# A change to a kernel

A Trainium2 kernel in raw Bass. Each change is traced through the code before it is run; then its result is given, and at the end why.

## The inputs

From the reference program:

~~~python
kernel_name = 'mk_decoder_preln_d1_seqx_r4_06ee3f'
~~~

The reference program's inputs, by name, type and shape:

~~~text
x: float32 [2, 1024, 256]
ctx_1024: float32 [2, 77, 256]
mask_BxS2_ik0: int32 [2, 77]
L0_attn_W_in: float32 [256, 4096]
L0_attn_b_in: float32 [4096]
L0_attn_W_out: float32 [1024, 256]
L0_attn_b_out: float32 [256]
L0_xattn_Wq: float32 [256, 256]
L0_xattn_bq: float32 [256]
L0_xattn_Wk: float32 [256, 256]
L0_xattn_bk: float32 [256]
L0_xattn_Wv: float32 [256, 256]
L0_xattn_bv: float32 [256]
L0_xattn_Wo: float32 [256, 256]
L0_xattn_bo: float32 [256]
L0_ffn_gate_w: float32 [8, 256]
L0_ffn_rms_w: float32 [256]
L0_ffn_W1: float32 [8, 704, 256]
L0_ffn_W2: float32 [8, 704, 256]
L0_ffn_W3: float32 [8, 256, 704]
~~~

## The kernel

This version passes the check below. Parts that the changes do not touch are left out, as marked.

~~~python
from contextlib import ExitStack
import concourse.bass as bass
from concourse import mybir
ALU = mybir.AluOpType
ACT = mybir.ActivationFunctionType
AX = mybir.AxisListType
F32 = mybir.dt.float32
F32R = mybir.dt.float32r
U32 = mybir.dt.uint32
P = 128
B, T, D = 2, 1024, 256
H, DH = 16, 64
DC = D // P
NT = B * T // P
SB = T // P
HALF = T // 2
G = B * H
PAIRS = G // 2
EPS_D, EPS_LN, EPS_RMS = 1e-4, 1e-5, 1e-6
XH, XD = 16, D // 16
KC = 77
HPB = 4
HPC = XH // DC
LOGITS = ((0, 0, 0, 6), (1, 0, 6, 2), (1, 2, 8, 4), (2, 0, 12, 4))
LBANKS = ((0, 0, 6), (1, 6, 6), (2, 12, 4))
E, DE = 8, 704
NC = -(-DE // P)
DEH = DE // 2
ET = 2 * NT + E
NEG = -1e9
C_ID, C_SEL, C_SCALE, C_ONE, C_LO, C_HM, C_IOTA, C_UNIT, C_W = 0, 128, 192, 193, 194, 195, 203, 211, 212
R_TRI, R_ONES, R_POS, R_TILE, R_STEP, R_EXCL, R_SIGN, R_TOK = 0, P, 2 * P, 3 * P, 3 * P + ET, 3 * P + ET + NT, 3 * P + ET + NT + 9 * E, 3 * P + ET + NT + 10 * E
R_W = R_TOK + NT
# ... lines 34 to 58 left out
def program(nc, x, ctx_t, mask, w_in, b_in, w_out, w_x, b_cols, rows_in, gate_w, w1, w2, w3, consts, r_consts, out):
    with ExitStack() as ctx:
        def sb(name, shape, dt=F32):
            return ctx.enter_context(nc.sbuf_tensor(name, shape, dt))
        def psum(name, shape, dt=F32):
            return ctx.enter_context(nc.psum_tensor(name, shape, dt))
        def sem(name):
            return ctx.enter_context(nc.semaphore(name))
        ps_s = psum("ps_s", [P, 2, T])
        ps_o = psum("ps_o", [P, T])
        ps_p = psum("ps_p", [P, T])
        h_t = nc.dram_tensor("h_t", [PAIRS, P, T], F32, kind="Internal").ap()
        y_rows = nc.dram_tensor("y_rows", [NT * P, D], F32, kind="Internal").ap()
        o_rows = nc.dram_tensor("o_rows", [ET * P, D], F32, kind="Internal").ap()
        cst = sb("cst", [P, C_W])
# ... lines 74 to 92 left out
        wts = sb("wts", [P, 2, SB, T])
# ... lines 94 to 99 left out
        w_x_sb = sb("w_x_sb", [P, 4, DC, D])
        ctx_sb = sb("ctx_sb", [P, DC, B * KC])
        b_qk_x = sb("b_qk_x", [P, 2 * DC])
        brow = sb("brow", [P, 4, D])
        mask_i = sb("mask_i", [P, B * KC], mybir.dt.int32)
        mask_f = sb("mask_f", [P, B, KC])
        k_raw = sb("k_raw", [P, B * DC, KC])
        k_blk = sb("k_blk", [P, B * DC, HPC, KC])
        v_x = sb("v_x", [KC, B, XH, XD + 1])
# ... lines 109 to 136 left out
        room_at = [0]
        def take(n):
            room_at[0] += n
            return room[:, room_at[0] - n:room_at[0]]
# ... lines 141 to 144 left out
        y_in = take(2 * D).rearrange("p (s d) -> p s d", s=2)
        y_tt = take(2 * D).rearrange("p (s c t) -> p s c t", s=2, c=DC)
        s_up = take(DE)
        h_sb = take(2 * DE).rearrange("p (s n) -> p s n", s=2)
        h_tt = take(2 * NC * P).rearrange("p (s n t) -> p s n t", s=2, n=NC)
        o_sb = take(2 * D).rearrange("p (s d) -> p s d", s=2)
        w_o = room[:, w_end:w_end + H // 2 * D].rearrange("p (q n) -> p q n", n=D)
        room_at[0] = w_end
        oh_lo = take(2 * NT * P).rearrange("p (r s) -> p r s", s=P)
        oh_hi = take(2 * NT * ET).rearrange("p (r e) -> p r e", e=ET)
        rc = take(R_W)
        a17 = take((NT + 1) * E).rearrange("p (n e) -> p n e", e=E)
        over = take(E * NT).rearrange("p (e n) -> p e n", e=E)
        nt_e = take(E)
        ex_t = take(9 * E).rearrange("p (k e) -> p k e", e=E)
        starts = take(9)
        st128 = take(E)
        past = take(ET * (E - 1)).rearrange("p (i e) -> p i e", e=E - 1)
        tab_f = take(2 * ET + 9)
        base = take(NT * E).rearrange("p (n e) -> p n e", e=E)
        pick = take(NT * E).rearrange("p (n e) -> p n e", e=E)
        slot_f = take(2 * NT)
        hl_f = take(4 * NT)
        o_tok = room[:, 0:2 * NT * D].rearrange("p (k n d) -> p k n d", k=2, n=NT)
        tab_i = sb("tab_i", [P, 2 * ET + 9], mybir.dt.int32)
        slot_i = sb("slot_i", [P, 2 * NT], U32)
        hl_i = sb("hl_i", [P, 4 * NT], U32)
        tok_i = sb("tok_i", [P, ET], U32)
        tok_now = sb("tok_now", [P, 2], U32)
        names = ("x_in", "c_in", "stats_ok", "aggr_ok", "std_ok", "rstd_ok", "xn_ok", "tr_ok", "xnt_ok",
                 "w_even", "w_odd", "qk_proj", "vg_proj", "norm_mm", "v_turned", "s_ready", "av_done",
# ... lines 176 to 179 left out
                 "x1_ok", "st_ok", "mv_ok", "xn2_ok", "xnt2_ok", "ptd_ok", "den_ok", "o_ok", "qt_ok", "ot_ok", "l_ok",
                 "lmax_ok", "x2_ok", "st2_ok", "mv2_ok", "xin_ok", "y_ok", "yt_ok", "gl_ok", "yr_out",
                 "pta_ok", "lr1", "r1_ok", "lr2", "r2_ok", "ms_ok", "lr3", "r3_ok", "exp_ok",
                 "x1b_ok", "sub_ok", "base_ok", "top_ok", "topi_ok", "topf_ok", "dlt_ok", "pe_ok", "pw_ok", "wf_ok",
                 "rc_in", "oh_ok", "a_ok", "rank_mm", "rt_ok", "tab_ok", "slot_ok", "hl_ok", "oh2_ok", "tok_mm", "tok_ok",
                 "e_in", "now_first", "now_even", "now_odd", "yg_even", "yg_odd", "yt2_mm", "ytt_ok", "ug_mm", "silu_ok", "hm_ok", "th_a", "th_b",
                 "hta_ok", "htd_ok", "w3_mm", "o_ok2", "os_even", "os_odd", "og0", "og1", "og2", "og3", "acc_ok", "sum_ok", "done")
        s = {n: sem(n) for n in names}
        S_ = type("Sems", (), s)
        ident = cst[:, C_ID:C_ID + P]
        xn = wts[:, 0, 0:4, :].rearrange("p a (b d) -> p (a b) d", d=D)
        block = ctx.enter_context(nc.Block())
        def rs_rows(par):
            return slice(64, 128) if par == 0 else slice(0, 64)
        def v_rows(par):
            return slice(0, 64) if par == 0 else slice(64, 128)
        @block.sync
        def _(sp):
            sp.dma_start(x_sb[:], x.rearrange("b (n p) d -> p (b n) d", p=P)).then_inc(S_.x_in, 16)
            sp.dma_start(cst[:], consts).then_inc(S_.c_in, 16)
            sp.dma_start(b_qk[:], b_in[0]).then_inc(S_.c_in, 16)
            sp.dma_start(b_vg[:], b_in[1]).then_inc(S_.c_in, 16)
            for c in range(DC):
                sp.dma_start(ctx_sb[:, c], ctx_t[c * P:(c + 1) * P]).then_inc(S_.c_in, 16)
            for k in range(4):
                sp.dma_start(w_x_sb[:, k], w_x[k].rearrange("(c p) n -> p c n", p=P)).then_inc(S_.c_in, 16)
            sp.dma_start(b_qk_x[:], b_cols).then_inc(S_.c_in, 16)
            for k in range(4):
                sp.dma_start(brow[:, k], rows_in[k:k + 1].partition_broadcast(P)).then_inc(S_.c_in, 16)
            sp.dma_start(mask_i[:], mask.partition_broadcast(P)).then_inc(S_.c_in, 16)
            sp.dma_start(gate_sb[:], gate_w.rearrange("(c p) e -> p c e", p=P)).then_inc(S_.c_in, 16)
            def load_head(col, par):
                src = w_in.rearrange("(c p) n -> p c n", p=P)[:, :, bass.ds(col, 4 * DH)]
                sp.dma_start(w_head[:, par], src).then_inc((S_.w_even, S_.w_odd)[par], 16)
            def store_pair(p):
                sp.wait_ge(S_.x_in, 16)
                sp.wait_ge(S_.h_ok, 2 * p + 2)
                sp.dma_start(h_t[bass.ds(p, 1)].rearrange("a p t -> p (a t)"), h_pair[:]).then_inc(S_.h_out, 16)
            load_head(0, 0)
            load_head(4 * DH, 1)
            for par in range(2):
                sp.wait_ge(S_.vg_proj, par + 1)
                load_head((2 + par) * 4 * DH, par)
            for b in range(B):
                p0 = b * H // 2
                with sp.Fori(max(p0, 2), p0 + H // 2) as p:
                    for par in range(2):
# ... lines 227 to 234 left out
            def load_tile(i):
                src = h_t.rearrange("(b q) p t -> b p q t", b=B)[bass.ds((i >> 3) & 1, 1), :, :, bass.ds((i & 7) * P, P)]
                sp.dma_start(h_tile, src.rearrange("b p q t -> p (b q) t")).then_inc(S_.ht_in, 16)
            def store_rows(i):
                sp.wait_ge(S_.x_in, 16)
                sp.wait_ge(S_.y_ok, i + 1)
                sp.dma_start(y_rows[bass.ds(i * P, P)], y_n).then_inc(S_.yr_out, 16)
# ... lines 242 to 264 left out
            with sp.Fori(1, E // 2) as e2:
                for slot in range(2):
                    used = sp.value_load(tab_i[0:1, bass.ds(2 * ET + 2 * e2 + slot - 1, 1)], min_val=1, max_val=ET)
                    sp.wait_ge(S_.x_in, 16)
                    sp.wait_ge(S_.e_in, 64 * (2 * e2 + slot))
                    sp.wait_ge(S_.w3_mm, used)
                    load_expert(2 * e2 + slot, slot)
            for k in range(4):
                t = slice(k * NT // 4, (k + 1) * NT // 4)
                sp.wait_ge(S_.acc_ok, k + 1)
                sp.dma_start(out.rearrange("b (n p) d -> p (b n) d", p=P)[:, t], x_sb[:, t]).then_inc(S_.done, 16)
            sp.wait_ge(S_.done, 64)
        @block.tensor
        def _(pe):
            pe.wait_ge(S_.c_in, 256)
            for b in range(B):
                for c in range(DC):
                    for cc in range(DC):
                        pe.matmul(ps_p[:, (b * DC + c) * KC:(b * DC + c + 1) * KC], w_x_sb[:, 1, cc, c * P:(c + 1) * P],
                                  ctx_sb[:, cc, b * KC:(b + 1) * KC], start=cc == 0, stop=cc == DC - 1)
            for b in range(B):
                for cc in range(DC):
                    mm = pe.matmul(ps_p[0:KC, HALF + b * D:HALF + (b + 1) * D], ctx_sb[:, cc, b * KC:(b + 1) * KC],
                                   w_x_sb[:, 2, cc, :], start=cc == 0, stop=cc == DC - 1)
            mm.then_inc(S_.kv_mm, 1)
            pe.wait_ge(S_.xn_ok, 1)
            for n in range(NT // 4):
                for c in range(DC):
                    k = n * DC + c
                    if k >= 4:
                        pe.wait_ge(S_.xnt_ok, k - 3)
                    dst = ps_s[:, (k % 4) // 2, (k % 2) * 512:(k % 2) * 512 + 512]
                    for i in range(4):
                        mm = pe.transpose(dst[:, i * P:(i + 1) * P], xn[:, 4 * n + i, c * P:(c + 1) * P], ident)
                    mm.then_inc(S_.tr_ok, 1)
            pe.wait_ge(S_.xnt_ok, NT // 4 * DC)
            pe.wait_ge(S_.kv_ok, 1)
            def project(g, p, par, k):
                tok = ((p >> 3) & 1) * T
                for th in range(2):
                    for c in range(DC):
                        mm = pe.matmul(ps_p[:, th * HALF:(th + 1) * HALF], w_head[:, par, c, k * P:(k + 1) * P],
                                       xn_t[:, c, bass.ds(tok + th * HALF, HALF)], start=c == 0, stop=c == DC - 1)
                mm.then_inc((S_.qk_proj, S_.vg_proj)[k], 1)
            def project_qk(g, p, par, first):
                pe.wait_ge((S_.w_even, S_.w_odd)[par], 16 * (p + 1))
                if not first:
                    pe.wait_ge(S_.v_ok, g - 1)
                project(g, p, par, 0)
# ... lines 314 to 320 left out
            def project_vg(g, p, par, last):
                if last:
                    pe.wait_ge(S_.v_ok, g)
                else:
                    pe.wait_ge(S_.norms_ok, g + 2)
                project(g, p, par, 1)
            def turn_v(g, par):
# ... lines 328 to 332 left out
                mm.then_inc(S_.v_turned, 1)
            def distances(g, b, first):
                if b == 0:
                    pe.wait_ge(S_.split_ok, g + 1)
# ... lines 337 to 341 left out
                    pe.matmul(ps_s[:, b % 2, t], ka[:, b * P:(b + 1) * P], qa[:, t], start=True, stop=False)
                    mm = pe.matmul(ps_s[:, b % 2, t], kb[:, b * P:(b + 1) * P], qb[:, t], start=False, stop=True)
                mm.then_inc(S_.s_ready, 1)
            def values(g, par, b, first):
                if b == 0:
                    pe.wait_ge(S_.v_ok, g + 1)
                    if not first:
                        pe.wait_ge(S_.oraw_ok, g)
                if b % 2 == 0:
                    pe.wait_ge(S_.w_ok, 4 * g + b // 2 + 1)
                for th in range(2):
                    t = slice(th * HALF, (th + 1) * HALF)
                    mm = pe.matmul(ps_o[:, t], v_aug[:, par, b, :], wts[:, par, b, t], start=b == 0, stop=b == SB - 1)
                if b == SB - 1:
                    mm.then_inc(S_.av_done, 1)
            def head(g, p, par, n, last=False):
                for b in range(SB):
                    distances(g, b, n == 0)
                    if b == 1 and not last:
                        project_qk(g + 1, p + par, 1 - par, n == 0)
                    if n >= 1 and 2 <= b <= 5:
                        values(g - 1, 1 - par, b - 2, n == 1)
                    if b == 3 and not last:
                        square_norms(g + 1)
                    if b == 4:
                        project_vg(g, p, par, last)
                if n >= 1:
                    values(g - 1, 1 - par, 4, False)
                turn_v(g, par)
                for b in range(5, SB):
                    if n >= 1:
                        values(g - 1, 1 - par, b, False)
# ... lines 374 to 442 left out
            def turn_o(i):
                pe.wait_ge(S_.o_ok, i + 1)
                for c in range(DC):
                    mm = pe.transpose(bank_x[:, c * P:(c + 1) * P], o_x.rearrange("p h d -> p (h d)")[:, c * P:(c + 1) * P], ident)
                mm.then_inc(S_.ot_mm, 1)
            def x_out(i):
                pe.wait_ge(S_.ot_ok, i + 1)
                for c in range(DC):
                    mm = pe.matmul(bank_x[:, 0:D], o_t[:, c, :], w_x_sb[:, 3, c, :], start=c == 0, stop=c == DC - 1)
                mm.then_inc(S_.out_mm, 1)
# ... lines 453 to 459 left out
            def gates(i):
                pe.wait_ge(S_.yt_ok, i + 1)
                for c in range(DC):
                    mm = pe.matmul(bank_b[:, 0:E], y_tile[:, c, :], gate_sb[:, c, :], start=c == 0, stop=c == DC - 1)
                mm.then_inc(S_.gl_mm, 1)
# ... lines 465 to 510 left out
            def turn_in(i, par, k):
                pe.wait_ge((S_.yg_even, S_.yg_odd)[par], 16 * (k + 1))
                if not (isinstance(i, int) and i == 0):
                    pe.wait_ge(S_.ytt_ok, i)
                for c in range(DC):
                    mm = pe.transpose(ps_o[:, c * P:(c + 1) * P], y_in[:, par, c * P:(c + 1) * P], ident)
                mm.then_inc(S_.yt2_mm, 1)
# ... lines 518 to 525 left out
            def turn_h(i, par, lead):
                pe.wait_ge(S_.c_in, 256)
                pe.wait_ge(S_.hm_ok, 2 * i + 2)
                for n in range(NC):
                    m = min(P, DE - n * P)
                    if n == 0 and not lead:
                        pe.wait_ge(S_.hta_ok, i)
                    if n == 4 and not lead:
                        pe.wait_ge(S_.htd_ok, i)
                    mm = pe.transpose(ps_p[0:m, n * P:(n + 1) * P], h_sb[:, par, n * P:n * P + m], ident)
                    if n == 3:
                        mm.then_inc(S_.th_a, 1)
                mm.then_inc(S_.th_b, 1)
            def down(i, par, slot, lead):
                pe.wait_ge(S_.hta_ok, i + 1)
                pe.wait_ge(S_.htd_ok, i + 1)
                if not lead:
                    pe.wait_ge(S_.o_ok2, i)
                for n in range(NC):
                    m = min(P, DE - n * P)
                    mm = pe.matmul(ps_o[:, HALF:HALF + D], h_tt[0:m, par, n], w3_sb[0:m, bass.ds(slot, 1), n],
                                   start=n == 0, stop=n == NC - 1)
                mm.then_inc(S_.w3_mm, 1)
            def slot_of(i):
                return pe.value_load(tab_i[0:1, bass.ds(ET + i, 1)], min_val=0, max_val=1)
            def expert_tile(i, par, k, n, last=False):
                slot = slot_of(i)
                count = pe.value_load(tab_i[0:1, bass.ds(i, 1)], min_val=64, max_val=64 * E)
                pe.wait_ge(S_.e_in, count)
                pe.wait_ge(S_.ytt_ok, i + 1)
                up_gate(i, par, 0, slot, n == 0)
                if n >= 1:
                    turn_h(i - 1, 1 - par, n == 1)
                up_gate(i, par, 1, slot, n == 0)
                if not last:
                    turn_in(i + 1, 1 - par, k + par)
                if n >= 1:
                    down(i - 1, 1 - par, slot_of(i - 1), n == 1)
            pe.wait_ge(S_.tab_ok, 1)
            pe.wait_ge(S_.gl_ok, NT)
            turn_in(0, 0, 0)
            expert_tile(0, 0, 0, 0)
            expert_tile(1, 1, 0, 1)
            with pe.Fori(1, ET // 2 - 1) as k:
                expert_tile(2 * k, 0, k, 2)
                expert_tile(2 * k + 1, 1, k, 2)
            expert_tile(ET - 2, 0, ET // 2 - 1, 2)
            expert_tile(ET - 1, 1, ET // 2 - 1, 2, last=True)
            turn_h(ET - 1, 1, False)
            down(ET - 1, 1, slot_of(ET - 1), False)
        @block.vector
        def _(dve):
            dve.memset(eps_d[:], EPS_D)
            dve.memset(eps_ln[:], EPS_LN)
            dve.memset(eps_rms[:], EPS_RMS)
            dve.memset(v_x[:], 1.0)
            dve.memset(v_aug[:], 1.0).then_inc(S_.eps_ok, 1)
            dve.wait_ge(S_.x_in, 16)
            for i in range(NT):
                bn = dve.bn_stats(stats[:, i, :], x_sb[:, i, :])
# ... lines 586 to 597 left out
            for k in range(NT // 4 * DC):
                n, c = k // DC, k % DC
                dve.wait_ge(S_.tr_ok, k + 1)
                dve.tensor_copy(xn_t[:, c, n * 512:(n + 1) * 512],
                                ps_s[:, (k % 4) // 2, (k % 2) * 512:(k % 2) * 512 + 512]).then_inc(S_.xnt_ok, 1)
            dve.wait_ge(S_.c_in, 256)
            dve.tensor_scalar(mask_f[:].rearrange("p b k -> p (b k)"), mask_i[:], NEG, None, ALU.mult)
            dve.wait_ge(S_.kv_mm, 1)
            for b in range(B):
                for c in range(DC):
                    kk = dve.tensor_scalar(k_raw[:, b * DC + c], ps_p[:, (b * DC + c) * KC:(b * DC + c + 1) * KC],
                                           b_qk_x[:, DC + c:DC + c + 1], None, ALU.add)
            kk.then_inc(S_.k_ok, 1)
            dve.wait_ge(S_.k_ok, 1)
            for bc in range(B * DC):
                dve.tensor_tensor(k_blk[:, bc], k_raw[:, bc].unsqueeze(1).broadcast_to([P, HPC, KC]),
                                  cst[:, C_HM:C_HM + HPC].unsqueeze(2).broadcast_to([P, HPC, KC]), ALU.mult)
            for b in range(B):
                vv = dve.tensor_tensor(v_x[:, b, :, 0:XD], ps_p[0:KC, HALF + b * D:HALF + (b + 1) * D].rearrange("p (h d) -> p h d", d=XD),
                                       brow[0:KC, 1].rearrange("p (h d) -> p h d", d=XD), ALU.add)
            vv.then_inc(S_.kv_ok, 1)
            def head_of(p, par):
                return (p & (H // 2 - 1)) * 2 + par
            def copy_qk(g, p, par, first):
                dve.wait_ge(S_.qk_proj, g + 1)
                if not first:
                    dve.wait_ge(S_.hi2_ok, 2 * g)
                dve.tensor_scalar(qk[:], ps_p[:], b_qk[:, bass.ds(head_of(p, par), 1)], cst[:, C_SCALE:C_SCALE + 1],
                                  ALU.add, ALU.mult).then_inc(S_.qk_ok, 1)
            def split(g, first):
                if not first:
                    dve.wait_ge(S_.s_ready, 8 * g)
                dve.wait_ge(S_.qk_ok, g + 1)
                dve.tensor_copy(qa[0:64], qk[0:64])
                dve.tensor_copy(ka[64:128], qk[64:128]).then_inc(S_.hi_ok, 1)
                dve.wait_ge(S_.hi_ok, g + 1)
                dve.tensor_tensor(qa[64:128], qk[0:64], qa[0:64], ALU.subtract)
                dve.tensor_tensor(kb[0:64], qk[64:128], ka[64:128], ALU.subtract)
            def copy_norms(g):
                dve.wait_ge(S_.norm_mm, g + 1)
                dve.tensor_scalar(norms[64:128], ps_p[64:128], cst[64:128, C_ONE:C_ONE + 1], None,
                                  ALU.add).then_inc(S_.norms_ok, 1)
                dve.wait_ge(S_.norms_ok, g + 1)
                dve.tensor_copy(norms_hi[64:128], norms[64:128]).then_inc(S_.norms_hi_ok, 1)
            def low_norms(g):
                dve.wait_ge(S_.norms_hi_ok, g + 1)
                dve.scalar_tensor_tensor(out=qb[64:96], in0=norms_hi[64:96].bitcast(F32), scalar=cst[64:96, C_LO:C_LO + 1],
                                         in1=norms[64:96], op0=ALU.mult, op1=ALU.add)
                dve.scalar_tensor_tensor(out=kb[64:96], in0=norms_hi[96:128].bitcast(F32), scalar=cst[96:128, C_LO:C_LO + 1],
                                         in1=norms[96:128], op0=ALU.mult, op1=ALU.add).then_inc(S_.split_ok, 1)
            def copy_vg(g, p, par, n):
                dve.wait_ge(S_.vg_proj, g + 1)
                if n >= 2:
                    dve.wait_ge(S_.gr_ok, g - 1)
                dve.tensor_scalar(vg[:, par], ps_p[:], b_vg[:, bass.ds(head_of(p, par), 1)], None, ALU.add).then_inc(S_.vg_ok, 1)
            def copy_v(g, par):
                dve.wait_ge(S_.v_turned, g + 1)
                dve.tensor_copy(v_aug[:, par, :, v_rows(par)],
                                ps_p[:, 0:SB * DH].rearrange("p (b d) -> p b d", d=DH)).then_inc(S_.v_ok, 1)
            def copy_values(g):
                dve.wait_ge(S_.av_done, g + 1)
                dve.tensor_copy(o_raw[:], ps_o[:]).then_inc(S_.oraw_ok, 1)
            def guard(g, par, b):
                dve.wait_ge(S_.s_ready, 8 * g + b + 1)
                dve.tensor_scalar(wts[:, par, b, :], ps_s[:, b % 2, :], 0.0, None, ALU.max).then_inc(S_.max_ok, 1)
            def gate(g, p, par, first):
                dve.wait_ge(S_.gr_ok, g + 1)
                if par == 0 and not first:
                    dve.wait_ge(S_.h_out, 16 * p)
                dve.tensor_tensor(h_pair[v_rows(par)], o_raw[v_rows(par)], g_r[64:128], ALU.mult).then_inc(S_.h_ok, 1)
            def head(g, p, par, n, last=False):
                if n >= 2:
                    copy_values(g - 2)
                for b in range(SB):
                    guard(g, par, b)
                    if b == 1 and not last:
                        copy_qk(g + 1, p + par, 1 - par, False)
                    if b == 3 and not last:
                        copy_norms(g + 1)
                    if b == 4:
                        copy_vg(g, p, par, n)
                        if n >= 2:
                            gate(g - 2, p - 1, par, False if not isinstance(p, int) else p == 1)
                if not last:
                    split(g + 1, False)
                    low_norms(g + 1)
                copy_v(g, par)
            copy_qk(0, 0, 0, True)
            split(0, True)
            copy_norms(0)
            low_norms(0)
            head(0, 0, 0, 0)
            head(1, 0, 1, 1)
            head(2, 1, 0, 2)
            head(3, 1, 1, 2)
            with dve.Fori(2, PAIRS - 1) as p:
                head(2 * p, p, 0, 2)
                head(2 * p + 1, p, 1, 2)
            head(G - 2, PAIRS - 1, 0, 2)
# ... lines 697 to 702 left out
            def xt(i):
                return x_sb[:, bass.ds(i, 1), :].rearrange("p a d -> p (a d)")
# ... lines 705 to 718 left out
            def norm_x(i, n):
                dve.wait_ge(S_.r1_ok, i + 1)
                dve.wait_ge(S_.mv_ok, i + 1)
                if n >= 1:
                    dve.wait_ge(S_.xt_mm, i)
                dve.tensor_scalar(xn2, x1s[:], mv2[:, 0, 0:1], r2[:, 0:1], ALU.subtract, ALU.mult).then_inc(S_.xn2_ok, 1)
            def copy_xt(i):
                dve.wait_ge(S_.xt_mm, i + 1)
                dve.tensor_copy(xn2_t.rearrange("p c t -> p (c t)"), bank_b[:, 0:D]).then_inc(S_.xnt2_ok, 1)
            def copy_q(i):
                dve.wait_ge(S_.q_mm, i + 1)
                for c in range(DC):
                    q = dve.tensor_scalar(q_t[:, c], bank_b[:, c * P:(c + 1) * P], b_qk_x[:, c:c + 1], XD ** -0.5, ALU.add, ALU.mult)
                q.then_inc(S_.qt_ok, 1)
# ... lines 733 to 747 left out
            def probs_t(i, k, n):
                dve.wait_ge(S_.pt_mm, 4 * i + k + 1)
                if n >= 1:
                    dve.wait_ge(S_.avx_mm, i)
                dve.tensor_copy(p_t[:, HPB * k:HPB * (k + 1), :].rearrange("p h t -> p (h t)"),
                                ps_p[0:KC, HALF:2 * HALF]).then_inc(S_.ptd_ok, 1)
            def divide(i):
                dve.wait_ge(S_.avx_mm, i + 1)
                av = bank_x[:, 0:XH * (XD + 1)].rearrange("p (h d) -> p h d", d=XD + 1)
                dve.reciprocal(den[:], av[:, :, XD]).then_inc(S_.den_ok, 1)
                dve.wait_ge(S_.den_ok, i + 1)
                dve.tensor_tensor(o_x, av[:, :, 0:XD], den[:].unsqueeze(2).broadcast_to([P, XH, XD]), ALU.mult).then_inc(S_.o_ok, 1)
            def copy_o(i):
                dve.wait_ge(S_.ot_mm, i + 1)
                dve.tensor_copy(o_t.rearrange("p c t -> p (c t)"), bank_x[:, 0:D]).then_inc(S_.ot_ok, 1)
# ... lines 763 to 770 left out
            def moments2(i):
                dve.wait_ge(S_.xb_ok, 1)
                dve.wait_ge(S_.st2_ok, i + 1)
                dve.bn_aggr(mv2[:, 1, :], st2[:, 1, :]).then_inc(S_.mv2_ok, 1)
            def norm_x2(i, n):
                dve.wait_ge(S_.r2_ok, i + 1)
                if n >= 1:
                    dve.wait_ge(S_.base_ok, i)
                dve.tensor_scalar(xin, x2s[:], mv2[:, 1, 0:1], r2[:, 1:2], ALU.subtract, ALU.mult).then_inc(S_.xin_ok, 1)
            def expert_in(i, n):
                dve.wait_ge(S_.r3_ok, i + 1)
                if n >= 1:
                    dve.wait_ge(S_.yr_out, 16 * i)
                dve.scalar_tensor_tensor(out=y_n, in0=xin, scalar=r2[:, 2:3], in1=brow[:, 3], op0=ALU.mult,
                                         op1=ALU.mult).then_inc(S_.y_ok, 1)
            def copy_y(i):
                dve.wait_ge(S_.yt_mm, i + 1)
                dve.tensor_copy(y_tile.rearrange("p c t -> p (c t)"), bank_b[:, 0:D]).then_inc(S_.yt_ok, 1)
            def copy_gates(i):
                dve.wait_ge(S_.gl_mm, i + 1)
                dve.tensor_copy(gl[:, bass.ds(i, 1), :].rearrange("p a e -> p (a e)"), bank_b[:, 0:E]).then_inc(S_.gl_ok, 1)
# ... lines 792 to 866 left out
            dve.tensor_tensor(past, rc[:, R_TILE:R_TILE + ET].unsqueeze(2).broadcast_to([P, ET, E - 1]),
                              starts[:, 1:E].unsqueeze(1).broadcast_to([P, ET, E - 1]), ALU.is_ge).then_inc(S_.rt_ok, 1)
            dve.wait_ge(S_.rt_ok, 5)
            dve.tensor_tensor(base, ps_s[:, 0, 0:NT * E].rearrange("p (n e) -> p n e", e=E),
                              st128.unsqueeze(1).broadcast_to([P, NT, E]), ALU.add).then_inc(S_.rt_ok, 1)
            dve.wait_ge(S_.rt_ok, 7)
            dve.tensor_reduce(tab_f[:, 0:ET], past, AX.X, ALU.add).then_inc(S_.rt_ok, 1)
            dve.tensor_tensor(pick, w_full[:, 0], base, ALU.mult).then_inc(S_.rt_ok, 1)
            dve.wait_ge(S_.rt_ok, 9)
            dve.tensor_scalar(tab_f[:, 0:ET], tab_f[:, 0:ET], 1.0, 64.0, ALU.add, ALU.mult)
            dve.tensor_tensor(past, past, rc[:, R_SIGN:R_SIGN + E - 1].unsqueeze(1).broadcast_to([P, ET, E - 1]), ALU.mult)
            dve.tensor_reduce(slot_f[:, 0:NT], pick, AX.X, ALU.add).then_inc(S_.rt_ok, 1)
            dve.wait_ge(S_.rt_ok, 10)
            dve.tensor_reduce(tab_f[:, ET:2 * ET], past, AX.X, ALU.add)
            dve.tensor_copy(tab_f[:, 2 * ET:], starts)
            dve.tensor_tensor(pick, w_full[:, 1], base, ALU.mult).then_inc(S_.rt_ok, 1)
            dve.wait_ge(S_.rt_ok, 11)
            dve.tensor_reduce(slot_f[:, NT:], pick, AX.X, ALU.add).then_inc(S_.rt_ok, 1)
            dve.tensor_copy(tab_i[:], tab_f).then_inc(S_.tab_ok, 1)
            dve.wait_ge(S_.rt_ok, 12)
            dve.tensor_copy(slot_i[:], slot_f).then_inc(S_.slot_ok, 1)
            dve.wait_ge(S_.slot_ok, 1)
            dve.tensor_scalar(hl_i[:, 0:2 * NT], slot_i[:], P.bit_length() - 1, None, ALU.logical_shift_right)
            dve.tensor_scalar(hl_i[:, 2 * NT:], slot_i[:], P - 1, None, ALU.bitwise_and).then_inc(S_.hl_ok, 1)
            dve.wait_ge(S_.hl_ok, 1)
            dve.tensor_copy(hl_f, hl_i[:]).then_inc(S_.hl_ok, 1)
            dve.wait_ge(S_.hl_ok, 2)
            dve.tensor_tensor(oh_hi, rc[:, R_TILE:R_TILE + ET].unsqueeze(1).broadcast_to([P, 2 * NT, ET]),
                              hl_f[:, 0:2 * NT].unsqueeze(2).broadcast_to([P, 2 * NT, ET]), ALU.is_equal).then_inc(S_.hl_ok, 1)
            dve.tensor_tensor(oh_lo, rc[:, R_POS:R_POS + P].unsqueeze(1).broadcast_to([P, 2 * NT, P]),
                              hl_f[:, 2 * NT:].unsqueeze(2).broadcast_to([P, 2 * NT, P]), ALU.is_equal)
# ... lines 898 to 904 left out
            def copy_in(i, par, n):
                dve.wait_ge(S_.yt2_mm, i + 1)
                if n >= 2:
                    dve.wait_ge(S_.ug_mm, 2 * i - 2)
                dve.tensor_copy(y_tt[:, par].rearrange("p c t -> p (c t)"), ps_o[:, 0:D]).then_inc(S_.ytt_ok, 1)
            def gated(i, par, j, n):
                dve.wait_ge(S_.silu_ok, 2 * i + j + 1)
                if j == 0 and n >= 2:
                    dve.wait_ge(S_.th_b, i - 1)
                t = slice(j * DEH, (j + 1) * DEH)
                dve.tensor_tensor(h_sb[:, par, t], s_up[:, t], ps_s[:, 1, j * HALF:j * HALF + DEH], ALU.mult).then_inc(S_.hm_ok, 1)
            def copy_h(i, par, n):
                dve.wait_ge(S_.th_b, i + 1)
                if n >= 2:
                    dve.wait_ge(S_.w3_mm, i - 1)
                m = DE - (NC - 1) * P
                dve.tensor_copy(h_tt[:, par, 4], ps_p[:, 4 * P:5 * P])
                dve.tensor_copy(h_tt[0:m, par, 5], ps_p[0:m, 5 * P:6 * P]).then_inc(S_.htd_ok, 1)
            def expert_tile(i, par, n, last=False):
                gated(i, par, 0, n)
                if n >= 1:
                    copy_h(i - 1, 1 - par, n - 1)
                gated(i, par, 1, n)
                if not last:
                    copy_in(i + 1, 1 - par, n + 1)
            copy_in(0, 0, 0)
            expert_tile(0, 0, 0)
            expert_tile(1, 1, 1)
            expert_tile(2, 0, 2)
            expert_tile(3, 1, 3)
            with dve.Fori(2, ET // 2 - 1) as k:
                expert_tile(2 * k, 0, 3)
                expert_tile(2 * k + 1, 1, 3)
            expert_tile(ET - 2, 0, 3)
            expert_tile(ET - 1, 1, 3, last=True)
            copy_h(ET - 1, 1, 3)
            dve.wait_ge(S_.base_ok, NT)
            dve.wait_ge(S_.pw_ok, 3)
            for c in range(4):
                dve.wait_ge((S_.og0, S_.og1, S_.og2, S_.og3)[c], 16 * 2 * NT // 4)
                for k in range(2):
                    for i in range(c * NT // 4, (c + 1) * NT // 4):
                        q = dve.scalar_tensor_tensor(out=x_sb[:, i], in0=o_tok[:, k, i], scalar=pw[:, 3 + k, i:i + 1],
                                                     in1=x_sb[:, i], op0=ALU.mult, op1=ALU.add)
                    q.then_inc(S_.sum_ok if k == 0 else S_.acc_ok, 1)
                    if k == 0:
                        dve.wait_ge(S_.sum_ok, c + 1)
        @block.scalar
        def _(act):
# ... lines 954 to 956 left out
            def chunk(par, c):
                return wts[:, par, 2 * c:2 * c + 2, :].rearrange("p b t -> p (b t)")
# ... lines 959 to 965 left out
            def head(g, par, n):
                for c in range(4):
                    act.wait_ge(S_.max_ok, 8 * g + 2 * c + 2)
                    act.activation(chunk(par, c), chunk(par, c), ACT.Sqrt).then_inc(S_.sqrt_ok, 1)
                act.preload_act_table_set("natural_log_exp_and_others")
                def ln(c):
                    act.wait_ge(S_.sqrt_ok, 4 * g + c + 1)
                    act.activation(chunk(par, c), chunk(par, c), ACT.Ln, bias=eps_d[:, 0:1]).then_inc(S_.ln_ok, 1)
                def exp(c):
                    act.wait_ge(S_.ln_ok, 4 * g + c + 1)
                    act.activation(chunk(par, c), chunk(par, c), ACT.Exp, scale=-2.0).then_inc(S_.w_ok, 1)
                ln(0)
                for c in range(4):
                    if c < 3:
                        ln(c + 1)
                    if n >= 1 and c == 3:
                        rows(g - 1, 1 - par, n == 1)
                    exp(c)
                if n >= 1 and 3 == 4:
                    rows(g - 1, 1 - par, n == 1)
# ... lines 986 to 991 left out
            def probs_t(i, k, n):
                act.wait_ge(S_.pt_mm, 4 * i + k + 1)
                if n >= 1:
                    act.wait_ge(S_.avx_mm, i)
                act.activation(p_t[:, HPB * k:HPB * (k + 1), :].rearrange("p h t -> p (h t)"), ps_p[0:KC, 0:HALF],
                               ACT.Copy).then_inc(S_.pta_ok, 1)
            def rstd_of(i, src, dst, scale, eps, logged, ready):
                act.activation(dst, src, ACT.Ln, bias=eps[:, 0:1], scale=scale).then_inc(logged, 1)
                act.wait_ge(logged, i + 1)
                act.activation(dst, dst, ACT.Exp, scale=-0.5).then_inc(ready, 1)
# ... lines 1002 to 1041 left out
            def copy_h(i, par, n):
                act.wait_ge(S_.th_a, i + 1)
                if n >= 2:
                    act.wait_ge(S_.w3_mm, i - 1)
                act.activation(h_tt[:, par, 0:4].rearrange("p n t -> p (n t)"), ps_p[:, 0:4 * P], ACT.Copy).then_inc(S_.hta_ok, 1)
            def copy_out(i, par, k, n):
                act.wait_ge(S_.w3_mm, i + 1)
                if n >= 2:
                    act.wait_ge((S_.os_even, S_.os_odd)[par], 16 * k)
                act.activation(o_sb[:, par], ps_o[:, HALF:HALF + D], ACT.Copy).then_inc(S_.o_ok2, 1)
            def expert_tile(i, par, k, n):
                silu(i, 0, n)
                if n >= 1:
                    copy_h(i - 1, 1 - par, n - 1)
                silu(i, 1, n)
                if n >= 1:
                    copy_out(i - 1, 1 - par, k if par else k - 1, n - 1)
            expert_tile(0, 0, 0, 0)
            expert_tile(1, 1, 0, 1)
            expert_tile(2, 0, 1, 2)
            expert_tile(3, 1, 1, 3)
            with act.Fori(2, ET // 2) as k:
                expert_tile(2 * k, 0, k, 3)
                expert_tile(2 * k + 1, 1, k, 3)
            copy_h(ET - 1, 1, 3)
            copy_out(ET - 1, 1, ET // 2 - 1, 3)
        @block.gpsimd
        def _(pool):
            unit = cst[:, C_UNIT:C_UNIT + 1].broadcast_to([P, T])
            def squares(g, first):
                pool.wait_ge(S_.qk_ok, g + 1)
                if not first:
                    pool.wait_ge(S_.hi2_ok, 2 * g)
                    pool.wait_ge(S_.norm_mm, g)
                pool.tensor_tensor(qk_sq[:], qk[:], qk[:], ALU.mult).then_inc(S_.sq_ok, 1)
            def gate_rows(g, par, first, after):
                pool.wait_ge(S_.sq_ok, after)
                pool.wait_ge(S_.r_ok, g + 1)
# ... lines 1080 to 1135 left out
            def fetch(k, par, n):
                i = 2 * k + par
                q = (S_.yg_even, S_.yg_odd)[par]
                now = (S_.now_even, S_.now_odd)[par] if n else S_.now_first
                pool.wait_ge(S_.tok_ok, 1)
                if n >= 1:
                    pool.wait_ge(q, 16 * k)
                    pool.wait_ge(S_.yt2_mm, i - 1)
                pool.tensor_copy(tok_now[:, par:par + 1], tok_i[:, bass.ds(i, 1)]).then_inc(now, 1)
                pool.wait_ge(S_.slot_ok, 1)
                pool.wait_ge(now, k if n else par + 1)
                pool.indirect_dma_start(out=y_in[:, par], out_offset=None, in_=y_rows,
                                        in_offset=bass.IndirectOffsetOnAxis(ap=tok_now[:, par:par + 1], axis=0)).then_inc(q, 16)
            def store(k, par):
                i = 2 * k + par
                pool.wait_ge(S_.tab_ok, 1)
                pool.wait_ge(S_.o_ok2, i + 1)
                pool.dma_start(o_rows[bass.ds(i * P, P)], o_sb[:, par]).then_inc((S_.os_even, S_.os_odd)[par], 16)
            pool.wait_ge(S_.yr_out, 16 * NT)
            fetch(0, 0, 0)
            fetch(0, 1, 0)
            with pool.Fori(1, ET // 2) as k:
                for par in range(2):
                    fetch(k, par, 1)
                    store(k - 1, par)
            for par in range(2):
                store(ET // 2 - 1, par)
            pool.wait_ge(S_.os_even, 8 * ET)
            pool.wait_ge(S_.os_odd, 8 * ET)
            for i in range(NT):
                for k in range(2):
                    r = k * NT + i
                    pool.indirect_dma_start(out=o_tok[:, k, i], out_offset=None, in_=o_rows,
                                            in_offset=bass.IndirectOffsetOnAxis(ap=slot_i[:, r:r + 1], axis=0)).then_inc(
                        (S_.og0, S_.og1, S_.og2, S_.og3)[i * 4 // NT], 16)
def kernel(x, ctx_1024, mask_BxS2_ik0, L0_attn_W_in, L0_attn_b_in, L0_attn_W_out, L0_attn_b_out,
           L0_xattn_Wq, L0_xattn_bq, L0_xattn_Wk, L0_xattn_bk, L0_xattn_Wv, L0_xattn_bv, L0_xattn_Wo, L0_xattn_bo,
           L0_ffn_gate_w, L0_ffn_rms_w, L0_ffn_W1, L0_ffn_W2, L0_ffn_W3):
    import numpy as np
    import concourse.bacc as bacc
    from concourse.bass_utils import run_bass_kernel_spmd
    a = np.asarray
    laid_out = {
        "x": a(x),
        "ctx_t": a(ctx_1024).transpose(2, 0, 1).reshape(D, B * KC),
        "mask": a(mask_BxS2_ik0).reshape(1, B * KC),
        "w_in": a(L0_attn_W_in),
        "b_in": a(L0_attn_b_in).reshape(H, 2, P).transpose(1, 2, 0),
        "w_out": a(L0_attn_W_out),
        "w_x": np.stack([a(w).T for w in (L0_xattn_Wq, L0_xattn_Wk, L0_xattn_Wv, L0_xattn_Wo)]),
        "b_cols": np.concatenate([a(b).reshape(DC, P).T for b in (L0_xattn_bq, L0_xattn_bk)], axis=1),
        "rows_in": np.stack([a(b) for b in (L0_attn_b_out, L0_xattn_bv, L0_xattn_bo, L0_ffn_rms_w)]),
        "gate_w": a(L0_ffn_gate_w).T,
        "w1": a(L0_ffn_W1).transpose(0, 2, 1),
        "w2": a(L0_ffn_W2).transpose(0, 2, 1),
        "w3": a(L0_ffn_W3).transpose(0, 2, 1),
        "consts": constants(np),
        "r_consts": router_constants(np),
    }
    nc = bacc.Bacc("TRN2", target_bir_lowering=False, num_devices=1)
    laid_out = {n: np.ascontiguousarray(v) for n, v in laid_out.items()}
    args = [nc.dram_tensor(f"in_{n}", v.shape, mybir.dt.from_np(v.dtype), kind="ExternalInput").ap() for n, v in laid_out.items()]
    out = nc.dram_tensor("out_y", (B, T, D), F32, kind="ExternalOutput").ap()
    program(nc, *args, out)
    r = run_bass_kernel_spmd(nc, [{f"in_{n}": v for n, v in laid_out.items()}], core_ids=[0])
    return r.results[0]["out_y"]
~~~

## The check

Each version is built for the chip and then run in the instruction-level simulator with its race detector on. The run must end, and the outputs must be finite and agree with the reference within bounds. A version can fail by a data race, a semaphore race, a deadlock, NaN or inf, wrong values, a read of memory that it has not written, or a refusal by the build. The simulator fills memory that was never written with NaN and refuses most reads of bytes that still belong to an earlier tile.

## Change 1, to the kernel above

~~~diff
--- before.py
+++ after.py
@@ -148,6 +148,7 @@
         h_sb = take(2 * DE).rearrange("p (s n) -> p s n", s=2)
         h_tt = take(2 * NC * P).rearrange("p (s n t) -> p s n t", s=2, n=NC)
         o_sb = take(2 * D).rearrange("p (s d) -> p s d", s=2)
+        zeros = wts[:, 1, 0:E * D // T, :].rearrange("p a (b d) -> p (a b) d", d=D)
         w_o = room[:, w_end:w_end + H // 2 * D].rearrange("p (q n) -> p q n", n=D)
         room_at[0] = w_end
         oh_lo = take(2 * NT * P).rearrange("p (r s) -> p r s", s=P)
@@ -160,13 +161,15 @@
         starts = take(9)
         st128 = take(E)
         past = take(ET * (E - 1)).rearrange("p (i e) -> p i e", e=E - 1)
-        tab_f = take(2 * ET + 9)
+        tab_f = take(2 * ET + 10)
         base = take(NT * E).rearrange("p (n e) -> p n e", e=E)
         pick = take(NT * E).rearrange("p (n e) -> p n e", e=E)
         slot_f = take(2 * NT)
         hl_f = take(4 * NT)
         o_tok = room[:, 0:2 * NT * D].rearrange("p (k n d) -> p k n d", k=2, n=NT)
-        tab_i = sb("tab_i", [P, 2 * ET + 9], mybir.dt.int32)
+        pairs_i = sb("pairs_i", [P, 1], mybir.dt.int32)
+        slot_n = sb("slot_n", [P, 2 * NT], U32)
+        tab_i = sb("tab_i", [P, 2 * ET + 10], mybir.dt.int32)
         slot_i = sb("slot_i", [P, 2 * NT], U32)
         hl_i = sb("hl_i", [P, 4 * NT], U32)
         tok_i = sb("tok_i", [P, ET], U32)
@@ -183,7 +186,7 @@
                  "x1b_ok", "sub_ok", "base_ok", "top_ok", "topi_ok", "topf_ok", "dlt_ok", "pe_ok", "pw_ok", "wf_ok",
                  "rc_in", "oh_ok", "a_ok", "rank_mm", "rt_ok", "tab_ok", "slot_ok", "hl_ok", "oh2_ok", "tok_mm", "tok_ok",
                  "e_in", "now_first", "now_even", "now_odd", "yg_even", "yg_odd", "yt2_mm", "ytt_ok", "ug_mm", "silu_ok", "hm_ok", "th_a", "th_b",
-                 "hta_ok", "htd_ok", "w3_mm", "o_ok2", "os_even", "os_odd", "og0", "og1", "og2", "og3", "acc_ok", "sum_ok", "done")
+                 "hta_ok", "htd_ok", "w3_mm", "o_ok2", "os_even", "os_odd", "og0", "og1", "og2", "og3", "zero_ok", "zero_out", "slotn_ok", "acc_ok", "sum_ok", "done")
         s = {n: sem(n) for n in names}
         S_ = type("Sems", (), s)
         ident = cst[:, C_ID:C_ID + P]
@@ -217,6 +220,8 @@
                 sp.dma_start(h_t[bass.ds(p, 1)].rearrange("a p t -> p (a t)"), h_pair[:]).then_inc(S_.h_out, 16)
             load_head(0, 0)
             load_head(4 * DH, 1)
+            sp.wait_ge(S_.zero_ok, 1)
+            sp.dma_start(o_rows[2 * NT * P:].rearrange("(n p) d -> p n d", p=P), zeros).then_inc(S_.zero_out, 16)
             for par in range(2):
                 sp.wait_ge(S_.vg_proj, par + 1)
                 load_head((2 + par) * 4 * DH, par)
@@ -280,11 +285,11 @@
             for b in range(B):
                 for c in range(DC):
                     for cc in range(DC):
-                        pe.matmul(ps_p[:, (b * DC + c) * KC:(b * DC + c + 1) * KC], w_x_sb[:, 1, cc, c * P:(c + 1) * P],
+                        pe.matmul(ps_o[:, (b * DC + c) * KC:(b * DC + c + 1) * KC], w_x_sb[:, 1, cc, c * P:(c + 1) * P],
                                   ctx_sb[:, cc, b * KC:(b + 1) * KC], start=cc == 0, stop=cc == DC - 1)
             for b in range(B):
                 for cc in range(DC):
-                    mm = pe.matmul(ps_p[0:KC, HALF + b * D:HALF + (b + 1) * D], ctx_sb[:, cc, b * KC:(b + 1) * KC],
+                    mm = pe.matmul(ps_o[0:KC, HALF + b * D:HALF + (b + 1) * D], ctx_sb[:, cc, b * KC:(b + 1) * KC],
                                    w_x_sb[:, 2, cc, :], start=cc == 0, stop=cc == DC - 1)
             mm.then_inc(S_.kv_mm, 1)
             pe.wait_ge(S_.xn_ok, 1)
@@ -298,7 +303,6 @@
                         mm = pe.transpose(dst[:, i * P:(i + 1) * P], xn[:, 4 * n + i, c * P:(c + 1) * P], ident)
                     mm.then_inc(S_.tr_ok, 1)
             pe.wait_ge(S_.xnt_ok, NT // 4 * DC)
-            pe.wait_ge(S_.kv_ok, 1)
             def project(g, p, par, k):
                 tok = ((p >> 3) & 1) * T
                 for th in range(2):
@@ -345,6 +349,8 @@
             def values(g, par, b, first):
                 if b == 0:
                     pe.wait_ge(S_.v_ok, g + 1)
+                    if first:
+                        pe.wait_ge(S_.kv_ok, 1)
                     if not first:
                         pe.wait_ge(S_.oraw_ok, g)
                 if b % 2 == 0:
@@ -563,18 +569,20 @@
                     down(i - 1, 1 - par, slot_of(i - 1), n == 1)
             pe.wait_ge(S_.tab_ok, 1)
             pe.wait_ge(S_.gl_ok, NT)
+            pairs = pe.value_load(pairs_i[0:1, 0:1], min_val=NT - 2, max_val=ET // 2 - 2) + 2
             turn_in(0, 0, 0)
             expert_tile(0, 0, 0, 0)
             expert_tile(1, 1, 0, 1)
-            with pe.Fori(1, ET // 2 - 1) as k:
+            with pe.Fori(1, pairs - 1) as k:
                 expert_tile(2 * k, 0, k, 2)
                 expert_tile(2 * k + 1, 1, k, 2)
-            expert_tile(ET - 2, 0, ET // 2 - 1, 2)
-            expert_tile(ET - 1, 1, ET // 2 - 1, 2, last=True)
-            turn_h(ET - 1, 1, False)
-            down(ET - 1, 1, slot_of(ET - 1), False)
+            expert_tile(2 * pairs - 2, 0, pairs - 1, 2)
+            expert_tile(2 * pairs - 1, 1, pairs - 1, 2, last=True)
+            turn_h(2 * pairs - 1, 1, False)
+            down(2 * pairs - 1, 1, slot_of(2 * pairs - 1), False)
         @block.vector
         def _(dve):
+            dve.memset(zeros, 0.0).then_inc(S_.zero_ok, 1)
             dve.memset(eps_d[:], EPS_D)
             dve.memset(eps_ln[:], EPS_LN)
             dve.memset(eps_rms[:], EPS_RMS)
@@ -601,21 +609,6 @@
                 dve.tensor_copy(xn_t[:, c, n * 512:(n + 1) * 512],
                                 ps_s[:, (k % 4) // 2, (k % 2) * 512:(k % 2) * 512 + 512]).then_inc(S_.xnt_ok, 1)
             dve.wait_ge(S_.c_in, 256)
-            dve.tensor_scalar(mask_f[:].rearrange("p b k -> p (b k)"), mask_i[:], NEG, None, ALU.mult)
-            dve.wait_ge(S_.kv_mm, 1)
-            for b in range(B):
-                for c in range(DC):
-                    kk = dve.tensor_scalar(k_raw[:, b * DC + c], ps_p[:, (b * DC + c) * KC:(b * DC + c + 1) * KC],
-                                           b_qk_x[:, DC + c:DC + c + 1], None, ALU.add)
-            kk.then_inc(S_.k_ok, 1)
-            dve.wait_ge(S_.k_ok, 1)
-            for bc in range(B * DC):
-                dve.tensor_tensor(k_blk[:, bc], k_raw[:, bc].unsqueeze(1).broadcast_to([P, HPC, KC]),
-                                  cst[:, C_HM:C_HM + HPC].unsqueeze(2).broadcast_to([P, HPC, KC]), ALU.mult)
-            for b in range(B):
-                vv = dve.tensor_tensor(v_x[:, b, :, 0:XD], ps_p[0:KC, HALF + b * D:HALF + (b + 1) * D].rearrange("p (h d) -> p h d", d=XD),
-                                       brow[0:KC, 1].rearrange("p (h d) -> p h d", d=XD), ALU.add)
-            vv.then_inc(S_.kv_ok, 1)
             def head_of(p, par):
                 return (p & (H // 2 - 1)) * 2 + par
             def copy_qk(g, p, par, first):
@@ -682,11 +675,29 @@
                     split(g + 1, False)
                     low_norms(g + 1)
                 copy_v(g, par)
+            def context():
+                dve.tensor_scalar(mask_f[:].rearrange("p b k -> p (b k)"), mask_i[:], NEG, None, ALU.mult)
+                dve.wait_ge(S_.kv_mm, 1)
+                for b in range(B):
+                    for c in range(DC):
+                        kk = dve.tensor_scalar(k_raw[:, b * DC + c], ps_o[:, (b * DC + c) * KC:(b * DC + c + 1) * KC],
+                                               b_qk_x[:, DC + c:DC + c + 1], None, ALU.add)
+                kk.then_inc(S_.k_ok, 1)
+                dve.wait_ge(S_.k_ok, 1)
+                for bc in range(B * DC):
+                    dve.tensor_tensor(k_blk[:, bc], k_raw[:, bc].unsqueeze(1).broadcast_to([P, HPC, KC]),
+                                      cst[:, C_HM:C_HM + HPC].unsqueeze(2).broadcast_to([P, HPC, KC]), ALU.mult)
+                for b in range(B):
+                    vv = dve.tensor_tensor(v_x[:, b, :, 0:XD], ps_o[0:KC, HALF + b * D:HALF + (b + 1) * D].rearrange("p (h d) -> p h d", d=XD),
+                                           brow[0:KC, 1].rearrange("p (h d) -> p h d", d=XD), ALU.add)
+                vv.then_inc(S_.kv_ok, 1)
             copy_qk(0, 0, 0, True)
             split(0, True)
             copy_norms(0)
             low_norms(0)
+            context()
             head(0, 0, 0, 0)
+            dve.wait_ge(S_.zero_out, 16)
             head(1, 0, 1, 1)
             head(2, 1, 0, 2)
             head(3, 1, 1, 2)
@@ -878,12 +889,14 @@
             dve.tensor_reduce(slot_f[:, 0:NT], pick, AX.X, ALU.add).then_inc(S_.rt_ok, 1)
             dve.wait_ge(S_.rt_ok, 10)
             dve.tensor_reduce(tab_f[:, ET:2 * ET], past, AX.X, ALU.add)
-            dve.tensor_copy(tab_f[:, 2 * ET:], starts)
+            dve.tensor_copy(tab_f[:, 2 * ET:2 * ET + 9], starts)
+            dve.tensor_scalar(tab_f[:, 2 * ET + 9:], starts[:, E:E + 1], -3.0, None, ALU.add)
             dve.tensor_tensor(pick, w_full[:, 1], base, ALU.mult).then_inc(S_.rt_ok, 1)
             dve.wait_ge(S_.rt_ok, 11)
             dve.tensor_reduce(slot_f[:, NT:], pick, AX.X, ALU.add).then_inc(S_.rt_ok, 1)
-            dve.tensor_copy(tab_i[:], tab_f).then_inc(S_.tab_ok, 1)
-            dve.wait_ge(S_.rt_ok, 12)
+            dve.tensor_copy(tab_i[:], tab_f).then_inc(S_.rt_ok, 1)
+            dve.wait_ge(S_.rt_ok, 13)
+            dve.tensor_scalar(pairs_i[:], tab_i[:, 2 * ET + 9:], 1, None, ALU.logical_shift_right).then_inc(S_.tab_ok, 1)
             dve.tensor_copy(slot_i[:], slot_f).then_inc(S_.slot_ok, 1)
             dve.wait_ge(S_.slot_ok, 1)
             dve.tensor_scalar(hl_i[:, 0:2 * NT], slot_i[:], P.bit_length() - 1, None, ALU.logical_shift_right)
@@ -932,12 +945,18 @@
             expert_tile(1, 1, 1)
             expert_tile(2, 0, 2)
             expert_tile(3, 1, 3)
-            with dve.Fori(2, ET // 2 - 1) as k:
+            dve.wait_ge(S_.tab_ok, 1)
+            pairs = dve.value_load(pairs_i[0:1, 0:1], min_val=NT - 2, max_val=ET // 2 - 2) + 2
+            with dve.Fori(2, pairs - 1) as k:
                 expert_tile(2 * k, 0, 3)
                 expert_tile(2 * k + 1, 1, 3)
-            expert_tile(ET - 2, 0, 3)
-            expert_tile(ET - 1, 1, 3, last=True)
-            copy_h(ET - 1, 1, 3)
+            expert_tile(2 * pairs - 2, 0, 3)
+            expert_tile(2 * pairs - 1, 1, 3, last=True)
+            copy_h(2 * pairs - 1, 1, 3)
+            dve.wait_ge(S_.slot_ok, 1)
+            dve.wait_ge(S_.os_even, 16 * pairs)
+            dve.wait_ge(S_.os_odd, 16 * pairs)
+            dve.tensor_copy(slot_n[:], slot_i[:]).then_inc(S_.slotn_ok, 1)
             dve.wait_ge(S_.base_ok, NT)
             dve.wait_ge(S_.pw_ok, 3)
             for c in range(4):
@@ -1060,11 +1079,13 @@
             expert_tile(1, 1, 0, 1)
             expert_tile(2, 0, 1, 2)
             expert_tile(3, 1, 1, 3)
-            with act.Fori(2, ET // 2) as k:
+            act.wait_ge(S_.tab_ok, 1)
+            pairs = act.value_load(pairs_i[0:1, 0:1], min_val=NT - 2, max_val=ET // 2 - 2) + 2
+            with act.Fori(2, pairs) as k:
                 expert_tile(2 * k, 0, k, 3)
                 expert_tile(2 * k + 1, 1, k, 3)
-            copy_h(ET - 1, 1, 3)
-            copy_out(ET - 1, 1, ET // 2 - 1, 3)
+            copy_h(2 * pairs - 1, 1, 3)
+            copy_out(2 * pairs - 1, 1, pairs - 1, 3)
         @block.gpsimd
         def _(pool):
             unit = cst[:, C_UNIT:C_UNIT + 1].broadcast_to([P, T])
@@ -1148,25 +1169,26 @@
                                         in_offset=bass.IndirectOffsetOnAxis(ap=tok_now[:, par:par + 1], axis=0)).then_inc(q, 16)
             def store(k, par):
                 i = 2 * k + par
-                pool.wait_ge(S_.tab_ok, 1)
+                pool.wait_ge(S_.x_in, 16)
                 pool.wait_ge(S_.o_ok2, i + 1)
                 pool.dma_start(o_rows[bass.ds(i * P, P)], o_sb[:, par]).then_inc((S_.os_even, S_.os_odd)[par], 16)
             pool.wait_ge(S_.yr_out, 16 * NT)
             fetch(0, 0, 0)
             fetch(0, 1, 0)
-            with pool.Fori(1, ET // 2) as k:
+            pool.wait_ge(S_.tab_ok, 1)
+            pairs = pool.value_load(pairs_i[0:1, 0:1], min_val=NT - 2, max_val=ET // 2 - 2) + 2
+            with pool.Fori(1, pairs) as k:
                 for par in range(2):
                     fetch(k, par, 1)
                     store(k - 1, par)
             for par in range(2):
-                store(ET // 2 - 1, par)
-            pool.wait_ge(S_.os_even, 8 * ET)
-            pool.wait_ge(S_.os_odd, 8 * ET)
+                store(pairs - 1, par)
+            pool.wait_ge(S_.slotn_ok, 1)
             for i in range(NT):
                 for k in range(2):
                     r = k * NT + i
                     pool.indirect_dma_start(out=o_tok[:, k, i], out_offset=None, in_=o_rows,
-                                            in_offset=bass.IndirectOffsetOnAxis(ap=slot_i[:, r:r + 1], axis=0)).then_inc(
+                                            in_offset=bass.IndirectOffsetOnAxis(ap=slot_n[:, r:r + 1], axis=0)).then_inc(
                         (S_.og0, S_.og1, S_.og2, S_.og3)[i * 4 // NT], 16)
 def kernel(x, ctx_1024, mask_BxS2_ik0, L0_attn_W_in, L0_attn_b_in, L0_attn_W_out, L0_attn_b_out,
            L0_xattn_Wq, L0_xattn_bq, L0_xattn_Wk, L0_xattn_bk, L0_xattn_Wv, L0_xattn_bv, L0_xattn_Wo, L0_xattn_bo,
~~~

### Trace

1. Hunks in order.
 - `zeros`: view of `wts[:, 1, 0:2, :]` as [P, 8, 256].
 - `tab_f` and `tab_i` widen 89 to 90 columns; new `pairs_i` [P,1] and `slot_n` [P,32].
 - Semaphores `zero_ok`, `zero_out`, `slotn_ok` are added.
 - SP: one DMA of `zeros` into `o_rows[4096:]`.
 - PE: K/V context matmuls move from `ps_p` to `ps_o`; the `kv_ok` wait moves into the first `values`.
 - PE expert loop: bounds come from `pairs`.
 - DVE: memset of `zeros` first; the context block becomes `context()`, called after `low_norms(0)`; `zero_out` is waited before `head(1)`.
 - DVE router: column 2·ET+9, an extra `rt_ok` increment, the shift into `pairs_i`, `tab_ok` moved.
 - DVE, ACT, Pool expert loops: bounds from `pairs`; the waits for all stores move from Pool to DVE, and gathers use `slot_n`.

2. `zeros` shape: E·D//T = 8·256/1024 = 2, and [2, 1024] splits into 8 rows of 256. `o_rows` has ET·P = 40·128 = 5120 rows; from 2·NT·P = 4096 there remain 1024 = 8·128, so `"(n p) d -> p n d"` gives [128, 8, 256]. The shapes match.

3. Who else touches `wts[:, 1, 0:2]` early? `xn` is `wts[:, 0, 0:4]`, the other half. The DVE memset increments `zero_ok`; SP waits for 1 before reading. The next printed writer is `guard(1, 1, 0)`, behind `dve.wait_ge(S_.zero_out, 16)`. ACT reaches chunk(1, 0) only after `max_ok` from those guards. `head(0)` uses par 0. SP does not block: the memset is the first DVE instruction and waits on nothing. Closed by the `zero_out` wait.

4. Can the zero DMA clash in DRAM with Pool stores to rows 4096 and above? DVE sees `zero_out` = 16 before `head(1)`, and a store needs `o_ok2`, which descends from ACT, PE and later DVE work. The full count of 16 means the data has landed. Ordered.

5. Context matmuls in `ps_o`. B·DC·KC = 308 columns, all in the first 512-column bank; V occupies columns 512 to 1023, the second bank. Each group finishes both cc steps before the next begins. The Trainium skill's PSUM page says a starting matmul clears bits over the whole bank, not data, so finished neighbours keep their values.

6. Is `ps_o` safe until `context()` reads it? The next printed PE writer is `values(0, …)` called from head n == 1 with first true. At b == 0 it runs `pe.wait_ge(S_.kv_ok, 1)` before its matmul. `kv_ok` is on the last DVE read of `ps_o`, and DVE completes its reads in queue order. At later trips `oraw_ok` takes over. A bank conflict would need PE in `ps_o` during `context()`; it is then only in `ps_s` and `ps_p` per the printed calls (`project`, transposes, distances). `square_norms` and `turn_v` are left out, though their results are read from `ps_p`.

7. What went with the removed `kv_ok` wait before `project`? It protected `ps_p` from overwriting K/V. Nothing earlier writes or reads `ps_p` now, so the first `project` needs only `xnt_ok` = 8 and the weights. K/V consumers on PE come much later than the first `values`, which carries the wait. On DVE, `mask_f`, `k_raw`, `k_blk`, `v_x` are written in `context()` before `head(0)`, before cross-attention.

8. Can moving it deadlock? `context()` waits `kv_mm`, issued as PE's first work after `c_in`, then its own `k_ok`. PE's wait for `kv_ok` falls in head 1 and DVE reaches `context()` before head 0. DVE needs nothing from PE beyond norms of head 0 for that. No cycle.

9. Count `rt_ok`. Around the printed part: `past` is followed by a wait of 5, then `base`, then a wait of 7. For the passing version 7 must be reachable, so `past` is the sixth increment and `base` the seventh. Then reduce 8, pick 9, slot_f 10, pick 11, slot_f 12, and the new `tab_i` copy 13. `dve.wait_ge(S_.rt_ok, 13)` is met exactly, and covers slot_f at 12. All printed increments are on DVE, so no foreign increment can meet it.

10. Is `tab_f` complete before the copy to `tab_i`? Columns 0:ET are finished by the in-place scalar op before increment 10. Columns ET:2ET, the nine starts and the new column all precede the pick with increment 11, which is waited. `starts` has 9 entries, so `starts[:, E:E+1]` is index 8, inside. `pairs_i` reads `tab_i` after 13 and carries `tab_ok`, so `tab_i` readers stay covered. The shift is on int32 in SBUF, like the existing U32 shift.

11. What is `starts[8]`? `load_expert` is gated by `used` = starts[e−1] tiles done, e.g. expert 2 waits starts[1], so starts are first tiles per expert and starts[8] is the used-tile total. Its computation is left out. 4096 assignments over 8 experts in tiles of 128 give 32 to 39. `pairs` = ((t−3)>>1)+2: 32 gives 16, 33 gives 17, 39 gives 20. Raw values 14 to 18 fit `min_val=NT - 2` = 14 and `max_val` = 18. Even t = 40 would give 18 raw, still in range.

12. Run the loops with t = 35, pairs = 18, tiles 0 to 35. PE: 0, 1, then k = 1..16 gives 2 to 33, then 34, 35 (last), then `turn_h`/`down` of 35. DVE: 0 to 3, k = 2..16 gives 4 to 33, then 34, 35, `copy_h(35)`. ACT: 0 to 3, k = 2..17 gives 4 to 35, then tail. Pool: fetch 0, 1, k = 1..17 fetches 2 to 35 and stores 0 to 33, then stores 34, 35. `turn_in` and `copy_in` both end at 35. All four agree. At the smallest pairs, 16, every loop is nonempty.

13. Does each engine have `pairs_i` before loading? PE, DVE, ACT and Pool each wait `tab_ok` ≥ 1 just before their `value_load`. Pool's `store` drops that wait, but both calls follow the one before the load. The `x_in` wait there is long satisfied.

14. Padding tile 35: the table holds expert 7, count 8·64 = 512, and SP loads all eight experts; its `used` ≤ starts[7] ≤ tiles run. `w3_mm` ends at 36. No starvation.

15. The end: DVE waits `os_even` and `os_odd` ≥ 16·18 = 288. Eighteen stores per parity supply exactly that. The last store needs `o_ok2` = 36, from `copy_out(35)`, from `down(35)`, from DVE's `copy_h(35)`, which is issued before the wait. No cycle. The copy into `slot_n` then releases Pool, so the gather sees all stores landed.

16. `o_tok` overlays `room[:, 0:8192]`. Pool writes it only after `slotn_ok`, hence after all stores, `w3_mm` and `copy_h`. Expert loads are ordered before PE's waits on e_in = 512, because an expert-7 tile runs if that expert has any tokens, which 512 expected tokens make likely. Gathered rows are below 2·pairs·128, and every other row holds zeros, so no unwritten row is met. Values up to 5119 copy exactly.

17. Space: `room` grows one word inside its second layout and SBUF gains a few hundred bytes at most; the size of `room` is in left-out lines, as is the total, so neither can be closed by sum. Register-valued loop bounds and wait counts built from `pairs` use the same expression kinds as the loop variables.

18. Weighing: every semaphore total, loop range and buffer lifetime traced agrees. The riskiest new access is `context()` reading `ps_o`, closed by `pe.wait_ge(S_.kv_ok, 1)` in the first `values`; next is the gather, closed by the `slotn_ok` chain. Residual risk lies in the unseen size of `room` and builder handling of the dynamic bounds. The forecast is a pass.

Verdict before the run: it passes the check (chance of passing: 80 in 100).

### Result

The version passed the check.

## Why change 1 passed

A near version was refused by the build:

~~~text
negative_wait: it waits on a semaphore against a negative constant, or a register that may be negative, for which a chip waits for ever: leave such a wait out: ['Activation_tmp_4228', 'Activation_tmp_4235', 'DVE_tmp_3705', 'DVE_tmp_3709', 'DVE_tmp_3712', 'DVE_tmp_3717', 'DVE_tmp_3722', 'DVE_tmp_3727', 'DVE_tmp_3731', 'DVE_tmp_3735', 'PE_tmp_2258', 'PE_tmp_22
~~~

From that version to this one (the hunks that bear on the fault; 5 others are left out):

~~~diff
--- before.py
+++ after.py
@@ -567,5 +570,5 @@
             pe.wait_ge(S_.tab_ok, 1)
             pe.wait_ge(S_.gl_ok, NT)
-            pairs = pe.value_load(pairs_i[0:1, 0:1], min_val=NT, max_val=ET // 2)
+            pairs = pe.value_load(pairs_i[0:1, 0:1], min_val=NT - 2, max_val=ET // 2 - 2) + 2
             turn_in(0, 0, 0)
             expert_tile(0, 0, 0, 0)
@@ -886,5 +891,5 @@
             dve.tensor_reduce(tab_f[:, ET:2 * ET], past, AX.X, ALU.add)
             dve.tensor_copy(tab_f[:, 2 * ET:2 * ET + 9], starts)
-            dve.tensor_scalar(tab_f[:, 2 * ET + 9:], starts[:, E:E + 1], 1.0, None, ALU.add)
+            dve.tensor_scalar(tab_f[:, 2 * ET + 9:], starts[:, E:E + 1], -3.0, None, ALU.add)
             dve.tensor_tensor(pick, w_full[:, 1], base, ALU.mult).then_inc(S_.rt_ok, 1)
             dve.wait_ge(S_.rt_ok, 11)
@@ -942,5 +947,5 @@
             expert_tile(3, 1, 3)
             dve.wait_ge(S_.tab_ok, 1)
-            pairs = dve.value_load(pairs_i[0:1, 0:1], min_val=NT, max_val=ET // 2)
+            pairs = dve.value_load(pairs_i[0:1, 0:1], min_val=NT - 2, max_val=ET // 2 - 2) + 2
             with dve.Fori(2, pairs - 1) as k:
                 expert_tile(2 * k, 0, 3)
@@ -1076,5 +1081,5 @@
             expert_tile(3, 1, 1, 3)
             act.wait_ge(S_.tab_ok, 1)
-            pairs = act.value_load(pairs_i[0:1, 0:1], min_val=NT, max_val=ET // 2)
+            pairs = act.value_load(pairs_i[0:1, 0:1], min_val=NT - 2, max_val=ET // 2 - 2) + 2
             with act.Fori(2, pairs) as k:
                 expert_tile(2 * k, 0, k, 3)
@@ -1172,5 +1177,5 @@
             fetch(0, 1, 0)
             pool.wait_ge(S_.tab_ok, 1)
-            pairs = pool.value_load(pairs_i[0:1, 0:1], min_val=NT, max_val=ET // 2)
+            pairs = pool.value_load(pairs_i[0:1, 0:1], min_val=NT - 2, max_val=ET // 2 - 2) + 2
             with pool.Fori(1, pairs) as k:
                 for par in range(2):
~~~

The place most likely to break is the set of wait counts after the shortened loops, now register values built from `pairs`. The near version loaded `pairs` whole and was refused with `negative_wait`: "a register that may be negative".

Its tail waits subtract a constant from that register. On ACT, `copy_h(2 * pairs - 1, …)` waits `w3_mm` at 2·pairs−2, and `copy_out` waits `os_odd` at 16·(pairs−1). Those are exactly two, matching the two `Activation_tmp` names. On DVE the distinct counts with a negative constant are 4p−1, 4p−2, 4p−3, 4p−4, 2p−1, 2p−2, 2p−3 and 2p−4 (p for `pairs`): eight, matching the eight `DVE_tmp` names.

`+ 2` after `value_load`, paired with `-3.0` in the table, keeps the trip count and makes p = raw+2. The lowest of those counts, 2p−4, becomes 2·raw+0, so no constant is negative. With `min_val=NT` the real counts were positive as well, so the checker likely judged the form of the expression. The message states the rule; how the builder bounds a register is not printed.

The hunks left out seem to hold the zero fill (the printed line offsets, +3 and then +5, fit its lines), but the message says nothing of it. A run without it is not shown.

On a chip. No chip run of this version is shown, and a pass in the simulator leaves that open.

The trace in hindsight. The forecast was right. Steps 11 and 12 hold: raw 14 to 18, `pairs` 16 to 20, and equal tile ranges on four engines, all of which recount correctly.

Step 17 misleads in "use the same expression kinds as the loop variables", since the same form does not mean the same acceptance: the near version's tail counts such as 2·pairs−2 were refused although counts on loop variables passed. What matters is that raw+2 leaves the least count at 2·raw+0, which no step computed.

Step 16 leaned on a guess ("512 expected tokens make likely"). Steps 6, 11 and 14 touched left-out lines, and step 17 left the size of `room` open. The pass settles the space and the acceptance of the dynamic bounds.

To carry over. When a loop bound becomes a loaded register, write out each wait count after the loop as register plus constant. A negative constant can be refused by the build even where `min_val` makes the true count positive.
